# A change to a kernel

A Trainium2 kernel in raw Bass. Each change is traced through the code before it is run; then its result is given, and at the end why.

## The inputs

The reference program's inputs, by name, type and shape:

~~~text
x: float32 [2, 64, 256]
ctx_1024: float32 [2, 1024, 256]
L0_xattn_wq: float32 [1024, 256]
L0_xattn_wk: float32 [256, 256]
L0_xattn_wv: float32 [256, 256]
L0_xattn_wo: float32 [256, 1024]
L0_xattn_q_norm_w: float32 [64]
L0_xattn_k_norm_w: float32 [64]
L0_attn_input_norm_w: float32 [256]
L0_attn_a_log: float32 [256]
L0_attn_c_out: float32 [256]
L0_attn_d_skip: float32 [256]
L0_attn_ff_norm_w: float32 [256]
L0_attn_ff_fc_w: float32 [512, 256]
L0_attn_ff_proj_w: float32 [256, 512]
L0_ffn_router_w: float32 [256, 8]
L0_ffn_router_b: float32 [8]
L0_ffn_W1: float32 [8, 256, 128]
L0_ffn_b1: float32 [8, 128]
L0_ffn_W2: float32 [8, 128, 256]
L0_ffn_b2: float32 [8, 256]
L1_xattn_Wq: float32 [256, 256]
L1_xattn_bq: float32 [256]
L1_xattn_Wk: float32 [256, 256]
L1_xattn_bk: float32 [256]
L1_xattn_Wv: float32 [256, 256]
L1_xattn_bv: float32 [256]
L1_xattn_Wo: float32 [256, 256]
L1_xattn_bo: float32 [256]
L1_attn_Wq: float32 [256, 256]
L1_attn_bq: float32 [256]
L1_attn_Wk: float32 [256, 256]
L1_attn_bk: float32 [256]
L1_attn_Wv: float32 [256, 256]
L1_attn_bv: float32 [256]
L1_attn_Wo: float32 [256, 256]
L1_attn_bo: float32 [256]
L1_ffn_gate_w: float32 [256, 16]
L1_ffn_gate_b: float32 [16]
L1_ffn_shared_wg: float32 [256, 128]
L1_ffn_shared_wu: float32 [256, 128]
L1_ffn_shared_wd: float32 [128, 256]
L1_ffn_experts_wg: float32 [16, 256, 128]
L1_ffn_experts_wu: float32 [16, 256, 128]
L1_ffn_experts_wd: float32 [16, 128, 256]
~~~

## The kernel

This version passes the check below. Parts that the changes do not touch are left out, as marked.

~~~python
from contextlib import ExitStack
import numpy as np
import concourse.bass as bass
from concourse import mybir
ALU = mybir.AluOpType
ACT = mybir.ActivationFunctionType
AX = mybir.AxisListType
F32 = mybir.dt.float32
F32R = mybir.dt.float32r
U32 = mybir.dt.uint32
P = 128
B, T, D = 2, 64, 256
KT = D // P
S = 1024
NKEY = S // P
NCTX = B * NKEY
CHUNK = 512
H0, HK0, D0 = 16, 4, 64
G0 = H0 // HK0
H1, D1 = 16, 16
GRP1 = P // (2 * D1)
TILES = B * H0 // 2
FF = 512
E0, F0 = 8, 128
# ... lines 25 to 31 stand in the diff
ROOTS = ["lnA", "q0", "lnB", "rmB", "rmC", "lnC", "lnD", "lnE", "lnF"]
KEPT = ["lnA", "n2", "lnC", "lnD", "lnE", "lnF"]
TURNS = ["lnA", "normed", "scan_out", "n2", "lnC", "lnD", "lnE", "lnF"]
def nth(order, name):
    return order.index(name) + 1
def offsets(fields):
    at, out = 0, {}
    for name, n in fields:
# ... lines 40 to 45 left out
def build(nc, t):
    with ExitStack() as ctx:
        known = {}
        def sem(name):
            if name not in known:
                known[name] = nc.alloc_semaphore(name=name)
            return known[name]
# ... lines 53 to 60 left out
        def new(name, shape, dt=F32):
            return place(name, shape, dt, region(4 * int(np.prod(shape[1:]))))
        r_ctx = region(4 * 2 * KT * B * S + 4 * 4 * KT * 512)
        ctx_hi = place("ctx_hi", [P, KT, B * S], F32R, r_ctx)
        ctx_lo = place("ctx_lo", [P, KT, B * S], F32R, r_ctx + 4 * KT * B * S)
        r_w = r_ctx + 8 * KT * B * S
        wkv_hi = [place(f"wkv_hi{l}", [P, KT, 512], F32R, r_w + l * 8 * KT * 512) for l in range(2)]
        wkv_lo = [place(f"wkv_lo{l}", [P, KT, 512], F32R, r_w + (2 * l + 1) * 4 * KT * 512) for l in range(2)]
# ... lines 69 to 73 left out
        kstack = place("kstack", [P, 4, B * S], F32R, r_k)
        wdn = place("wdn", [P, E1 + 1, D], F32, r_k)
        vals = new("vals", [P, NCTX, D])
        r_pt = region(4 * 4 * NKEY * 256)
        pt = place("pt", [P, 4, NKEY, 256], F32, r_pt)
        ctx_raw = place("ctx_raw", [P, 4, KT, CHUNK], F32, r_pt)
        wkv_raw = [place(f"wkv_raw{l}", [P, KT, 512], F32, r_pt + 4 * 4 * KT * CHUNK + l * 4 * KT * 512)
# ... lines 81 to 87 left out
        wq0 = place("wq0", [P, KT, H0 * D0], F32, r_p)
        qstack = [new(f"qstack_{x}", [P, B, H0, T], F32R) for x in ("hi", "lo")]
        rw0 = new("rw0", [P, KT, E0])
        b2 = new("b2", [P, D])
        wq1 = new("wq1", [P, KT, D])
# ... lines 93 to 107 stand in the diff
        xs = new("xs", [P, D])
        zn = new("zn", [P, D])
        zT = new("zT", [P, KT, P])
        wide = new("wide", [P, 1024])
        q_sb = place("q_sb", [P, H0, D0], F32, r_p + 4 * KT * H0 * D0)
        qdup0 = [place("qdup0_hi", [P, H0, 2, D0], F32R, r_p),
# ... lines 114 to 121 left out
        scratch = new("scratch", [P, D])
# ... lines 123 to 132 left out
        att_v = att_v_t[:]
        sm = new("sm", [P, 400])
        half = new("half", [P, 16])
        hid = place("hid", [P, 2, 2, P], F32, r_p)
# ... lines 137 to 146 stand in the diff
        def col(name, i):
            at = COL_AT[name][0] + i
            return cols[:, at:at + 1]
        def const(name):
            at, n = CONST_AT[name]
            return consts[:, at:at + n]
        ident = const("ident")
        small = {}
        def s_(name, n=1):
            if name not in small:
                small[name] = (sum(k for _, k in small.values()), n)
                assert sum(k for _, k in small.values()) <= 400
            at, n = small[name]
            return sm[:, at:at + n]
        def then(eng, ins, name, n=1):
            ins.then_inc(sem(name), 1)
            eng.wait_ge(sem(name), n)
        block = ctx.enter_context(nc.Block())
        def loaded(eng, name):
            eng.wait_ge(sem("dma_" + name), 16)
        @block.sync
        def _(sp):
# ... lines 169 to 183 stand in the diff
            load("wq1", wq1[:], t["wq1"])
            load("wo1", wo1[:], t["wo1"])
            load("gw1", gw1[:], t["gw1"])
            sp.wait_ge(sem("pv0"), 4)
            load("fc", fc[:], t["fc"])
# ... lines 189 to 191 left out
            sp.wait_ge(sem("kv_mm1"), NCTX)
# ... lines 193 to 195 left out
            sp.wait_ge(sem("score1"), TILES)
# ... lines 197 to 201 left out
        def _(pool):
            then(pool, pool.memset(half[:], -0.5), "half_set")
            def rsqrt(name, n=1):
                pool.wait_ge(sem("var"), nth(ROOTS, name))
                pool.tensor_tensor(s_(name + "_rs", n), s_(name + "_ve", n), half[:, 0:n],
                                   ALU.pow).then_inc(sem("root"), 1)
            def key_rsqrt(i):
                pool.wait_ge(sem("kvar"), i + 1)
                if i >= 2:
# ... lines 211 to 243 stand in the diff
                pe.wait_ge(sem(f"ksplit{l}"), i + 1)
                if i >= 2:
                    pe.wait_ge(sem(f"kstack{l}"), i - 1)
# ... lines 247 to 255 stand in the diff
                for k in range(KT):
                    mm = pe.transpose(dst_ps[:, k * P:(k + 1) * P], src[:, k * P:(k + 1) * P], ident)
                mm.then_inc(sem("turned"), 1)
            def q_turn(l, part, n):
                slot = 4 * part + n if l == 0 else part
# ... lines 261 to 267 stand in the diff
                                      src.bitcast(F32).rearrange("p x d -> p (x d)"), ident)
# ... lines 269 to 276 stand in the diff
                    pe.wait_ge(sem(f"exp{l}"), i - 1)
                h = 2 * r
                grp = h // 4
                for part in range(2):
                    for c in range(S // 512):
                        mm = pe.matmul(wide_ps[i % 2][:, c * 512:(c + 1) * 512],
# ... lines 283 to 285 left out
                mm.then_inc(sem(f"score{l}"), 1)
            def p_turn(l, i):
                pe.wait_ge(sem(f"norm{l}"), i + 1)
                for hf in range(2):
                    if i >= 1:
                        pe.wait_ge(sem(f"pt_{('even', 'odd')[hf]}{l}"), i)
                    elif l == 0:
                        pe.wait_ge(sem("kstack0"), NCTX)
                    else:
                        pe.wait_ge(sem("kstack1"), NCTX)
                    for j in range(4):
                        kt = 4 * hf + j
                        mm = pe.transpose(tr_ps[hf][:, j * P:(j + 1) * P],
                                          prob[:, i % 3, kt * P:(kt + 1) * P], ident)
                    mm.then_inc(sem(f"p_turn{l}"), 1)
            def pv(l, g):
# ... lines 302 to 305 left out
                elif g == 0:
                    pe.wait_ge(sem(f"v{l}"), NCTX)
                    pe.wait_ge(sem(f"kn{l}"), NCTX)
                b, hf = divmod(g, 2)
                for kt in range(NKEY):
                    v = vals[:, b * NKEY + kt, :]
                    if l == 0:
                        for j in range(2):
                            mm = pe.matmul(pv_ps[g % 2][64 * j:64 * j + 64, 0:256],
# ... lines 315 to 317 left out
                    else:
                        for j in range(4):
                            f = P * hf + 32 * j
                            mm = pe.matmul(pv_ps[g % 2][32 * j:32 * j + 32, 0:P], v[:, f:f + 32],
                                           pt[:, (2 * g + j // 2) % 4, kt, (j % 2) * P:(j % 2 + 1) * P],
                                           start=(kt == 0), stop=(kt == NKEY - 1))
                mm.then_inc(sem(f"pv{l}"), 1)
# ... lines 325 to 332 left out
            def linear(out, lhs, rhs, n):
                for k in range(n):
                    mm = pe.matmul(out, lhs(k), rhs(k), start=(k == 0), stop=(k == n - 1))
# ... lines 336 to 338 left out
            for i in range(2):
                kv_mm(0, i)
            pe.wait_ge(sem("kept"), nth(KEPT, "lnA"))
            loaded(pe, "wq0")
            for n in range(2):
# ... lines 344 to 356 stand in the diff
                if i >= 1:
                    k_turn(1, i - 1)
            pe.wait_ge(sem("pv_read0"), 4)
            loaded(pe, "wo0")
            linear(bank_a[:, 0:D], lambda k: oT[:, k].rearrange("p b t -> p (b t)"),
# ... lines 362 to 369 left out
            pe.wait_ge(sem("kept"), nth(KEPT, "n2"))
            loaded(pe, "fc")
            for j in range(FF // P):
                mm = linear(bank_b[:, j * P:(j + 1) * P], lambda k: fc[:, k, j * P:(j + 1) * P],
                            lambda k: zT[:, k, :], KT)
            mm.then_inc(sem("ff_h"), 1)
# ... lines 376 to 383 left out
            pe.wait_ge(sem("kept"), nth(KEPT, "lnC"))
# ... lines 385 to 388 left out
            for e in range(E0):
                mm = linear((bank_c, bank_d)[e // 4][:, (e % 4) * P:(e % 4 + 1) * P],
                            lambda k: w1[:, k, e * F0:(e + 1) * F0], lambda k: zT[:, k, :], KT)
                if e % 4 == 3:
                    mm.then_inc(sem("moe_h"), 1)
# ... lines 394 to 396 left out
            pe.transpose(bank_a[0:E0, 0:P], s_("route0", E0), ident).then_inc(sem("route_turn"), 1)
# ... lines 398 to 415 left out
            pe.wait_ge(sem("kept"), nth(KEPT, "lnD"))
# ... lines 417 to 429 left out
            pe.wait_ge(sem("kept"), nth(KEPT, "lnE"))
# ... lines 431 to 435 left out
            mm.then_inc(sem("att_qk"), 1)
# ... lines 437 to 439 left out
            linear(bank_a[:, 0:P], lambda k: wide[:, k * P:(k + 1) * P],
                   lambda k: wide[:, (2 + k) * P:(3 + k) * P], KT).then_inc(sem("att_s"), 1)
            pe.wait_ge(sem("att_p"), 1)
            pe.transpose(bank_c[:, 0:P], att_p, ident).then_inc(sem("att_p_turn"), 1)
# ... lines 444 to 447 left out
            mm.then_inc(sem("att_o"), 1)
# ... lines 449 to 452 left out
            pe.wait_ge(sem("kept"), nth(KEPT, "lnF"))
# ... lines 454 to 456 left out
            for n in range(E1 + 3):
                if n <= E1:
# ... lines 459 to 461 left out
                    for gu in range(2):
                        mm = linear(banks[n % 2][:, gu * P:(gu + 1) * P],
                                    lambda k: wgu[:, n, k, gu * F1:(gu + 1) * F1],
                                    lambda k: zT[:, k, :], KT)
                    mm.then_inc(sem("exp_gu"), 1)
                if n >= 2:
# ... lines 468 to 473 left out
                    pe.matmul(banks[2 + m % 2][:, 0:D], hid[:, m % 2, 1, :], wdn[:, m, :],
                              start=True, stop=True).then_inc(sem("exp_dn"), 1)
        @block.scalar
        def _(act):
            def v_copy(i):
# ... lines 479 to 509 stand in the diff
                               tr_ps[0][:].rearrange("p (k q) -> p k q", k=4),
                               ACT.Copy).then_inc(sem(f"pt_even{l}"), 1)
            def attention(l):
                for i in range(TILES + 2):
                    if i < TILES:
# ... lines 515 to 541 stand in the diff
            for e in range(E0):
# ... lines 543 to 550 stand in the diff
                act.activation(att_parts[:, n, :], bank_a[:, 0:P], func,
                               scale=scale).then_inc(sem("att_parts"), 1)
            act.wait_ge(sem("att_nmax"), 1)
            act.activation(att_e, att_theta, ACT.Exp, bias=s_("att_nmax"),
                           accum_out=s_("att_sum")).then_inc(sem("att_exp"), 1)
            act.wait_ge(sem("g_logit"), 1)
            act.activation(s_("g_tanh", E1), s_("g_logit", E1), ACT.Tanh, scale=0.5).then_inc(sem("g_tanh"), 1)
            for n in range(E1 + 1):
# ... lines 559 to 561 left out
                act.activation(hid[:, n % 2, 0, :], banks[n % 2][:, 0:P], ACT.Tanh,
                               scale=0.5).then_inc(sem("exp_tanh"), 1)
        @block.vector
        def _(dve):
            count = [0]
            def link(ins):
                count[0] += 1
                ins.then_inc(sem("dve_link"), 1)
                dve.wait_ge(sem("dve_link"), count[0])
            def layer_norm(name, src):
                link(dve.bn_stats(s_("bn", 6), src))
                link(dve.bn_aggr(s_(name + "_mv", 2), s_("bn", 6)))
                dve.tensor_scalar(s_(name + "_ve"), s_(name + "_mv", 2)[:, 1:2], LN_EPS, None,
                                  ALU.add).then_inc(sem("var"), 1)
                dve.wait_ge(sem("root"), nth(ROOTS, name))
                ins = dve.tensor_scalar(zn[:], src, s_(name + "_mv", 2)[:, 0:1], s_(name + "_rs"),
# ... lines 578 to 582 left out
            def rms(name, src, out, weight):
                link(dve.tensor_tensor_reduce(scratch[:], src, src, 1.0, 0.0, ALU.mult, ALU.add,
                                              s_(name + "_ss")))
                dve.tensor_scalar(s_(name + "_ve"), s_(name + "_ss"), 1.0 / D, RMS_EPS, ALU.mult,
                                  ALU.add).then_inc(sem("var"), 1)
                dve.wait_ge(sem("root"), nth(ROOTS, name))
                return dve.scalar_tensor_tensor(out, src, s_(name + "_rs"), weight, ALU.mult, ALU.mult)
            def keep_turned(name, ps):
# ... lines 591 to 611 stand in the diff
                                            AX.X, ALU.add), "kss", i + 1)
                if i >= 2:
# ... lines 614 to 648 stand in the diff
                dve.tensor_scalar(prob[:, i % 3], prob[:, i % 3], rsum[:, l, i:i + 1], None,
# ... lines 650 to 655 stand in the diff
                                tr_ps[1][:].rearrange("p (k q) -> p k q", k=4)
                                ).then_inc(sem(f"pt_odd{l}"), 1)
            def pv_read(l, g):
                dve.wait_ge(sem(f"pv{l}"), g + 1)
                b, hf = divmod(g, 2)
# ... lines 661 to 664 left out
                else:
                    link(dve.tensor_scalar(scratch[:, 0:T], pv_ps[g % 2][:, 0:T],
                                           const("pairmask")[:, 0:1], None, ALU.mult))
                    dve.scalar_tensor_tensor(oT[:, hf, b, :], pv_ps[g % 2][:, T:2 * T],
                                             const("pairmask")[:, 1:2], scratch[:, 0:T], ALU.mult,
                                             ALU.add).then_inc(sem("pv_read1"), 1)
# ... lines 671 to 688 left out
            def route(name, values, n, factor):
# ... lines 690 to 697 left out
                link(dve.tensor_scalar(s_(name + "_a", n), const("iota")[:, 0:n], at[:, 0:1], w[:, 0:1],
                                       ALU.is_equal, ALU.mult))
                link(dve.tensor_scalar(s_(name + "_b", n), const("iota")[:, 0:n], at[:, 1:2], w[:, 1:2],
                                       ALU.is_equal, ALU.mult))
# ... lines 702 to 746 stand in the diff
            rms("rmB", zn[:], normed, row("inw")).then_inc(sem("turn_in"), 1)
            PAD = T // 2
            then(dve, dve.memset(scan[:].rearrange("p i k b t -> p (i k b) t")[:, :, 0:PAD], 0.0), "scan_zero")
            dve.wait_ge(sem("decay"), 2)
            pw = s_("pow", 12)
# ... lines 752 to 754 left out
            dve.wait_ge(sem("turned"), nth(TURNS, "normed"))
            for k in range(KT):
                src = bank_c[:, k * P:(k + 1) * P].rearrange("p (b t) -> p b t", b=B)
                dve.tensor_copy(scan[:, 0, k, :, PAD:], src).then_inc(sem("scan"), 1)
                dve.tensor_scalar(skip[:, k], src, col("dskip", k), None, ALU.mult).then_inc(sem("skip"), 1)
            for s in range(6):
                for k in range(KT):
                    dve.wait_ge(sem("scan"), 2 * s + k + 1)
                    now, at = scan[:, s % 2, k], PAD - 2 ** s
                    dve.scalar_tensor_tensor(scan[:, (s + 1) % 2, k, :, PAD:], now[:, :, at:at + T],
                                             pw[:, 2 * s + k:2 * s + k + 1], now[:, :, PAD:],
                                             ALU.mult, ALU.add).then_inc(sem("scan"), 1)
            dve.wait_ge(sem("skip"), 2)
            for k in range(KT):
                dve.wait_ge(sem("scan"), 2 * 6 + k + 1)
                ins = dve.scalar_tensor_tensor(
# ... lines 771 to 807 stand in the diff
            for n in range(E0 // 2):
                dve.wait_ge(sem("moe_out"), n + 1)
                for j in range(2):
                    e = 2 * n + j
                    last = e == E0 - 1
                    link(dve.scalar_tensor_tensor(
# ... lines 814 to 831 stand in the diff
                    ps = (bank_a, bank_b)[part][:, n * P:(n + 1) * P].rearrange("p (b t) -> p b t", b=B)
                    for b in range(B):
                        ins = dve.tensor_tensor(
                            qstack[part][:, b, 4 * n:4 * n + 4, :],
                            ps[:, b].unsqueeze(1).to_broadcast([P, 4, T]),
                            const("headmask").unsqueeze(2).to_broadcast([P, 4, T]), ALU.mult)
                ins.then_inc(sem("q_stacked1"), 1)
# ... lines 839 to 843 left out
            for j in range(2 * KT):
                dve.tensor_scalar(wide[:, j * P:(j + 1) * P], bank_b[:, j * P:(j + 1) * P],
                                  col(("abq", "abk")[j // KT], j % KT), None,
                                  ALU.add).then_inc(sem("att_qk_sb"), 1)
# ... lines 848 to 854 left out
            dve.tensor_scalar(s_("att_nmax"), s_("att_max"), -1.0, None, ALU.mult).then_inc(sem("att_nmax"), 1)
            dve.wait_ge(sem("att_exp"), 1)
            link(dve.reciprocal(s_("att_rsum"), s_("att_sum")))
            dve.tensor_scalar(att_p, att_e, s_("att_rsum"), None, ALU.mult).then_inc(sem("att_p"), 1)
            dve.wait_ge(sem("att_p_turn"), 1)
            dve.tensor_copy(att_pT, bank_c[:, 0:P]).then_inc(sem("att_pT"), 1)
            dve.wait_ge(sem("att_o"), 1)
            dve.tensor_copy(zT[:].rearrange("p k n -> p (k n)"), bank_b[:, 0:D]).then_inc(sem("att_oT"), 1)
# ... lines 863 to 867 left out
            dve.tensor_tensor(s_("g_logit", E1), bank_b[:, 0:E1], row("gb"), ALU.add).then_inc(sem("g_logit"), 1)
# ... lines 869 to 872 left out
            for n in range(E1 + 3):
                if n <= E1:
# ... lines 875 to 879 left out
                    dve.tensor_tensor(hid[:, n % 2, 1, :], hid[:, n % 2, 0, :], banks[n % 2][:, P:2 * P],
                                      ALU.mult).then_inc(sem("exp_h"), 1)
                if n >= 2:
                    m = n - 2
                    dve.wait_ge(sem("exp_dn"), m + 1)
                    w = 0.5 if m == 0 else r1[:, m - 1:m]
# ... lines 886 to 892 stand in the diff
    a = {k: np.asarray(v) for k, v in inputs.items()}
    def by_rows(w):
        return w.reshape(-1, P, w.shape[-1]).transpose(1, 0, 2)
    L0, L1, A = "L0_xattn_", "L1_xattn_", "L1_attn_"
    ctxT = a["ctx_1024"].reshape(B * S, D).T.reshape(KT, P, 4, CHUNK).transpose(2, 1, 0, 3)
    wo0 = a[L0 + "wo"].T.reshape(2, 2, G0, D0, D).transpose(0, 2, 1, 3, 4).reshape(H0 * D0, D)
    eye = np.eye(P, dtype=np.float32)
# ... lines 900 to 906 stand in the diff
    }
# ... lines 908 to 914 stand in the diff
    on_p = lambda v: v.reshape(-1, P).T
    cols = {"alog": on_p(a["L0_attn_a_log"]), "cout": on_p(a["L0_attn_c_out"]),
            "dskip": on_p(a["L0_attn_d_skip"]), "b1": a["L0_ffn_b1"].T, "abq": on_p(a[A + "bq"]),
            "abk": on_p(a[A + "bk"])}
    arrays = {
# ... lines 920 to 931 left out
        "wq1": by_rows(a[L1 + "Wq"].T),
        "wo1": by_rows(a[L1 + "Wo"].T),
        "watt": np.stack([by_rows(a[A + n].T) for n in ("Wq", "Wk", "Wv", "Wo")], axis=1),
# ... lines 935 to 940 stand in the diff
    }
    nc = _bacc.Bacc("TRN2", target_bir_lowering=False, num_devices=1)
    fed, t = {}, {}
    for name, v in arrays.items():
        fed["in_" + name] = np.ascontiguousarray(v)
# ... lines 946 to 950 left out
~~~

## The check

Each version is built for the chip and then run in the instruction-level simulator with its race detector on. The run must end, and the outputs must be finite and agree with the reference within bounds. A version can fail by a data race, a semaphore race, a deadlock, NaN or inf, wrong values, a read of memory that it has not written, or a refusal by the build. The simulator fills memory that was never written with NaN and refuses most reads of bytes that still belong to an earlier tile.

## Change 1, to the kernel above

~~~diff
--- before.py
+++ after.py
@@ -25,7 +25,7 @@
 E1, F1 = 16, 128
 LN_EPS, RMS_EPS = 1e-5, 1e-6
 FAR = -1e30
-ROWS = [("qn", D0), ("kn", D0), ("inw", D), ("ffw", D), ("rb", E0), ("kv1b", 2 * D), ("bq1", D),
+ROWS = [("inw", D), ("ffw", D), ("rb", E0), ("kv1b", 2 * D), ("bq1", D),
         ("bo1", D), ("abv", D), ("abo", D), ("gb", E1)]
 COLS = [("alog", KT), ("cout", KT), ("dskip", KT), ("b1", E0), ("abq", KT), ("abk", KT)]
 CONSTS = [("ident", P), ("headmask", GRP1), ("pairmask", 2), ("theta0", P), ("iota", E1)]
@@ -93,15 +93,15 @@
         wo1 = new("wo1", [P, KT, D])
         gw1 = new("gw1", [P, KT, E1])
         rows = new("rows", [P, NROW])
+        qk_w = new("qk_w", [P, 3, D0])
         cols = new("cols", [P, NCOL])
         consts = new("consts", [P, NCONST])
-        ksp = new("ksp", [P, 2, 4, 2, 64], F32R)
-        kn = new("kn", [P, 2, D])
+        ksp = new("ksp", [P, 3, 4, 2, 64], F32R)
+        kn = new("kn", [P, 3, D])
         ksq = new("ksq", [P, 2, D])
         kss = new("kss", [P, 2, 4])
         kvar = new("kvar", [P, 2, 4])
         krs = new("krs", [P, 2, 4])
-        mx = new("mx", [P, 2, TILES])
         nmx = new("nmx", [P, 2, TILES])
         sums = new("sums", [P, 2, TILES])
         rsum = new("rsum", [P, 2, TILES])
@@ -137,10 +137,14 @@
         assert top[0] <= nc.sbuf_usable_end, (top[0], nc.sbuf_usable_end)
         banks = [ctx.enter_context(nc.psum_tensor(f"bank{i}", [P, 512], F32)) for i in range(4)]
         wide_ps = [ctx.enter_context(nc.psum_tensor(f"wide{i}", [P, 1024], F32)) for i in range(2)]
-        kv_ps, tr_ps = banks[0:2], banks[2:4]
+        tr_ps = banks[2:4]
         pv_ps = banks[0:2]
         W0, W1_ = wide_ps[0], wide_ps[1]
         bank_a, bank_b, bank_c, bank_d = W0[:, 0:512], W0[:, 512:1024], W1_[:, 0:512], W1_[:, 512:1024]
+        def kv_bank(l, i):
+            return banks[i % 4] if l == 0 else banks[i % 2]
+        def turn_bank(l, i):
+            return (bank_a, bank_b)[i % 2] if l == 0 else banks[2 + i % 2][:]
         def row(name):
             at, n = ROW_AT[name]
             return rows[:, at:at + n]
@@ -169,15 +173,17 @@
             def load(name, dst, src):
                 sp.dma_start(dst, src).then_inc(sem("dma_" + name), 16)
             load("x", xs[:], t["x"])
-            load("consts", consts[:], t["consts"])
             load("wkv0", wkv_raw[0][:], t["wkv0"])
             load("ctx0", ctx_raw[:, 0], t["ctxT"][0])
+            load("consts", consts[:], t["consts"])
+            load("ctx1", ctx_raw[:, 1], t["ctxT"][1])
             load("wq0", wq0[:], t["wq0"])
-            load("rows", rows[:], t["rows"].partition_broadcast(P))
-            for c in range(1, 4):
-                load(f"ctx{c}", ctx_raw[:, c], t["ctxT"][c])
+            load("qk_w", qk_w[:, 0:2], t["qk_rows"].partition_broadcast(P))
+            load("ctx2", ctx_raw[:, 2], t["ctxT"][2])
+            load("ctx3", ctx_raw[:, 3], t["ctxT"][3])
             load("wkv1", wkv_raw[1][:], t["wkv1"])
             load("cols", cols[:], t["cols"])
+            load("rows", rows[:], t["rows"].partition_broadcast(P))
             load("wo0", wo0[:], t["wo0"])
             load("rw0", rw0[:], t["rw0"])
             load("b2", b2[0:E0, :], t["b2"])
@@ -211,33 +217,74 @@
                     pool.wait_ge(sem("kn0"), i - 1)
                 pool.tensor_tensor(krs[:, i % 2], kvar[:, i % 2], half[:, 0:4],
                                    ALU.pow).then_inc(sem("krs"), 1)
+            def ctx_lo_part(c):
+                c, hf = divmod(c, 2)
+                pool.wait_ge(sem("ctx_hi"), c + 1)
+                n = CHUNK // 2
+                sl = slice(c * CHUNK + hf * n, c * CHUNK + (hf + 1) * n)
+                pool.tensor_tensor(ctx_lo[:, :, sl], ctx_raw[:, c, :, hf * n:(hf + 1) * n],
+                                   ctx_hi[:, :, sl].bitcast(F32), ALU.subtract).then_inc(sem("ctx_lo_pool"), 1)
             rsqrt("lnA")
             key_rsqrt(0)
             key_rsqrt(1)
+            ctx_lo_part(4)
             key_rsqrt(2)
-            rsqrt("q0", 16)
-            for i in range(3, NCTX):
+            key_rsqrt(3)
+            ctx_lo_part(5)
+            key_rsqrt(4)
+            pool.wait_ge(sem("var"), nth(ROOTS, "q0"))
+            for n in range(4):
+                pool.tensor_tensor(s_("q0_rs", 16)[:, 4 * n:4 * n + 4], s_("q0_ve", 16)[:, 4 * n:4 * n + 4],
+                                   half[:, 0:4], ALU.pow).then_inc(sem("q_root"), 1)
+                key_rsqrt(5 + n)
+            ctx_lo_part(6)
+            key_rsqrt(9)
+            ctx_lo_part(7)
+            for i in range(10, NCTX):
                 key_rsqrt(i)
-            for name in ("lnB", "rmB", "rmC", "lnC", "lnD", "lnE", "lnF"):
-                rsqrt(name)
+            pool.wait_ge(sem("wkv_split1"), 1)
+            pool.tensor_tensor(wkv_lo[1][:], wkv_raw[1][:], wkv_hi[1][:].bitcast(F32),
+                               ALU.subtract).then_inc(sem("wkv_split1"), 1)
+            def key_lo(i):
+                pool.wait_ge(sem("khi1"), i + 1)
+                pool.tensor_tensor(ksp[:, i % 3, :, 1, :], kn[:, i % 3].rearrange("p (h d) -> p h d", h=4),
+                                   ksp[:, i % 3, :, 0, :].bitcast(F32), ALU.subtract
+                                   ).then_inc(sem("ksplit1"), 1)
+            rsqrt("lnB")
+            rsqrt("rmB")
+            key_lo(0)
+            rsqrt("rmC")
+            for i in (1, 2, 3):
+                key_lo(i)
+            rsqrt("lnC")
+            for i in range(4, 12):
+                key_lo(i)
+            rsqrt("lnD")
+            for i in range(12, 16):
+                key_lo(i)
+            rsqrt("lnE")
+            rsqrt("lnF")
         @block.tensor
         def _(pe):
             def kv_mm(l, i):
                 c = i // 4
-                if i % 4 == 0 and l == 0:
-                    pe.wait_ge(sem("ctx_split"), 2 * (c + 1))
+                if i % 4 == 0 and l == 0 and c < 2:
+                    pe.wait_ge(sem("ctx_lo_dve"), c + 1)
+                if i % 2 == 0 and l == 0 and c >= 2:
+                    pe.wait_ge(sem("ctx_lo_pool"), i // 2 - 3)
                 if i == 0:
                     pe.wait_ge(sem(f"wkv_split{l}"), 2)
-                if i >= 2:
-                    pe.wait_ge(sem(f"kn{l}"), i - 1)
-                    pe.wait_ge(sem(f"v{l}"), i - 1)
+                ring = (4, 2)[l]
+                if i >= ring:
+                    pe.wait_ge(sem(f"kn{l}"), i - ring + 1)
+                    pe.wait_ge(sem(f"v{l}"), i - ring + 1)
                 elif l == 1:
                     pe.wait_ge(sem("pv_read0"), 4)
                 sl = slice(i * P, (i + 1) * P)
                 parts = [(ctx_hi, wkv_hi[l]), (ctx_lo, wkv_hi[l]), (ctx_hi, wkv_lo[l])]
                 for n, (a, w) in enumerate(parts):
                     for k in range(KT):
-                        mm = pe.matmul(kv_ps[i % 2][:], a[:, k, sl], w[:, k, :],
+                        mm = pe.matmul(kv_bank(l, i)[:], a[:, k, sl], w[:, k, :],
                                        start=(n == 0 and k == 0), stop=(n == 2 and k == KT - 1))
                 mm.then_inc(sem(f"kv_mm{l}"), 1)
             def k_turn(l, i):
@@ -247,9 +294,11 @@
                 elif l == 1:
                     pe.wait_ge(sem("pt_odd0"), TILES)
                     pe.wait_ge(sem("pt_even0"), TILES)
+                elif i == 0:
+                    pe.wait_ge(sem("kept"), nth(KEPT, "lnA"))
                 for h in range(4):
-                    mm = pe.transpose(tr_ps[i % 2][:, h * P:(h + 1) * P],
-                                      ksp[:, i % 2, h].bitcast(F32), ident)
+                    mm = pe.transpose(turn_bank(l, i)[:, h * P:(h + 1) * P],
+                                      ksp[:, i % 3, h].bitcast(F32), ident)
                 mm.then_inc(sem(f"k_turn{l}"), 1)
             def turn(name, src, dst_ps):
                 pe.wait_ge(sem("turn_in"), nth(TURNS, name))
@@ -261,7 +310,7 @@
                 pe.wait_ge(sem(f"q_split{l}"), part + 1)
                 if slot >= 2:
                     pe.wait_ge(sem(f"q_stacked{l}"), slot - 1)
-                dst = W0[:, (slot % 2) * 512:(slot % 2) * 512 + 512]
+                dst = (bank_c, bank_d)[slot % 2] if l == 0 else (bank_a, bank_b)[slot]
                 for j in range(4):
                     src = qdup0[part][:, 4 * n + j] if l == 0 else qdup1[part][:, j]
                     mm = pe.transpose(dst[:, j * P:(j + 1) * P],
@@ -269,8 +318,8 @@
                 mm.then_inc(sem(f"q_turn{l}"), 1)
             def score(l, i):
                 b, r = divmod(i, TILES // B)
-                if i % 8 == 0:
-                    pe.wait_ge(sem(f"kstack{l}"), NKEY * (b + 1))
+                if i == 0:
+                    pe.wait_ge(sem(f"kstack{l}"), NCTX)
                 if i == 0:
                     pe.wait_ge(sem(f"q_stacked{l}"), (8, 2)[l])
                 if i >= 2:
@@ -344,13 +393,14 @@
                 mm = linear(W1_[:, n * 512:(n + 1) * 512], lambda k: zT[:, k, :],
                             lambda k: wq0[:, k, n * 512:(n + 1) * 512], KT)
             mm.then_inc(sem("q0_mm"), 1)
-            for i in range(2, NCTX):
-                kv_mm(0, i)
-                k_turn(0, i - 2)
-                if i >= 8:
-                    q_turn(0, (i - 8) // 4, (i - 8) % 4)
-            k_turn(0, NCTX - 2)
-            k_turn(0, NCTX - 1)
+            for i in range(2, NCTX + 3):
+                if i < NCTX:
+                    kv_mm(0, i)
+                if i >= 3:
+                    k_turn(0, i - 3)
+                if i >= 12 and i < 16:
+                    q_turn(0, (i - 12) // 2, 2 * (i % 2))
+                    q_turn(0, (i - 12) // 2, 2 * (i % 2) + 1)
             attention(0)
             def step1(i):
                 kv_mm(1, i)
@@ -479,31 +529,39 @@
                 act.wait_ge(sem("kv_mm0"), i + 1)
                 if i >= 2:
                     act.wait_ge(sem("kss"), i - 1)
-                act.activation(ksq[:, i % 2], kv_ps[i % 2][:, 0:D], ACT.Square).then_inc(sem("ksq"), 1)
-                act.activation(vals[:, i], kv_ps[i % 2][:, D:2 * D], ACT.Copy).then_inc(sem("v0"), 1)
+                act.activation(ksq[:, i % 2], kv_bank(0, i)[:, 0:D], ACT.Square).then_inc(sem("ksq"), 1)
+                act.activation(vals[:, i], kv_bank(0, i)[:, D:2 * D], ACT.Copy).then_inc(sem("v0"), 1)
+            def k_hi(l, i):
+                act.wait_ge(sem(f"kn{l}"), i + 1)
+                if i >= 3:
+                    act.wait_ge(sem(f"k_turn{l}"), i - 2)
+                act.activation(ksp[:, i % 3, :, 0, :], kn[:, i % 3].rearrange("p (h d) -> p h d", h=4),
+                               ACT.Copy).then_inc(sem(f"khi{l}"), 1)
             def k_stack(l, i):
                 act.wait_ge(sem(f"k_turn{l}"), i + 1)
-                if l == 1 and i == 0:
-                    act.wait_ge(sem("score0"), TILES)
                 act.activation(kstack[:, :, i * P:(i + 1) * P],
-                               tr_ps[i % 2][:].rearrange("p (h k) -> p h k", h=4),
+                               turn_bank(l, i).rearrange("p (h k) -> p h k", h=4),
                                ACT.Copy).then_inc(sem(f"kstack{l}"), 1)
             def q_stack(slot):
                 part, n = divmod(slot, 4)
                 act.wait_ge(sem("q_turn0"), slot + 1)
-                for b in range(B):
-                    src = W0[:, (slot % 2) * 512:(slot % 2) * 512 + 512].rearrange(
-                        "p (h b t) -> p b h t", h=4, b=B)
-                    ins = act.activation(qstack[part][:, b, 4 * n:4 * n + 4, :], src[:, b], ACT.Copy)
-                ins.then_inc(sem("q_stacked0"), 1)
+                act.activation(qstack[part][:, :, 4 * n:4 * n + 4, :],
+                               (bank_c, bank_d)[slot % 2].rearrange("p (h b t) -> p b h t", h=4, b=B),
+                               ACT.Copy).then_inc(sem("q_stacked0"), 1)
+            def ctx_hi_part(c):
+                loaded(act, f"ctx{c}")
+                act.activation(ctx_hi[:, :, c * CHUNK:(c + 1) * CHUNK], ctx_raw[:, c],
+                               ACT.Copy).then_inc(sem("ctx_hi"), 1)
             def exp(l, i):
                 act.wait_ge(sem(f"nmx{l}"), i + 1)
                 if i >= 3:
                     act.wait_ge(sem(f"p_turn{l}"), 2 * (i - 2))
                 act.activation(prob[:, i % 3], wide_ps[i % 2][:], ACT.Exp, bias=nmx[:, l, i:i + 1],
-                               scale=SCALE[l], accum_out=sums[:, l, i:i + 1]).then_inc(sem(f"exp{l}"), 1)
+                               accum_out=sums[:, l, i:i + 1]).then_inc(sem(f"exp{l}"), 1)
             def pt_even(l, i):
                 act.wait_ge(sem(f"p_turn{l}"), 2 * i + 1)
+                if l == 0 and i == 4:
+                    act.wait_ge(sem("wkv_split1"), 2)
                 if i >= 8 and i % 4 == 0:
                     act.wait_ge(sem(f"pv{l}"), i // 4 - 1)
                 act.activation(pt[:, (i // 2) % 4, 0:4, (i % 2) * P:(i % 2 + 1) * P],
@@ -515,27 +573,47 @@
                         exp(l, i)
                     if i >= 2:
                         pt_even(l, i - 2)
+            loaded(act, "wkv0")
+            act.activation(wkv_hi[0][:], wkv_raw[0][:], ACT.Copy).then_inc(sem("wkv_split0"), 1)
+            ctx_hi_part(0)
+            ctx_hi_part(1)
+            for i in range(NCTX + 3):
+                if i < NCTX:
+                    v_copy(i)
+                if 1 <= i <= NCTX:
+                    k_hi(0, i - 1)
+                if i >= 3:
+                    k_stack(0, i - 3)
+                if i == 1:
+                    act.wait_ge(sem("q0_mm"), 1)
+                    act.activation(wide[:], W1_[:], ACT.Square).then_inc(sem("q_sq"), 1)
+                if i == 2:
+                    ctx_hi_part(2)
+                if i == 5:
+                    ctx_hi_part(3)
+                if i == 11:
+                    act.wait_ge(sem("q_ready"), 1)
+                    act.activation(qdup0[0][:], q_sb[:].unsqueeze(2).to_broadcast([P, H0, 2, D0]),
+                                   ACT.Copy).then_inc(sem("q_split0"), 1)
+                if 12 <= i < 16:
+                    q_stack(2 * (i - 12))
+                    q_stack(2 * (i - 12) + 1)
+            loaded(act, "wkv1")
+            act.activation(wkv_hi[1][:], wkv_raw[1][:], ACT.Copy).then_inc(sem("wkv_split1"), 1)
             loaded(act, "cols")
             then(act, act.activation(s_("ea", KT), cols[:, 0:KT], ACT.Exp), "decay")
             act.activation(s_("pow", 12)[:, 0:KT], s_("ea", KT), ACT.Exp, scale=-1.0).then_inc(sem("decay"), 1)
-            for i in range(2):
-                v_copy(i)
-            act.wait_ge(sem("q0_mm"), 1)
-            act.activation(wide[:], W1_[:], ACT.Square).then_inc(sem("q_sq"), 1)
-            for i in range(2, NCTX):
-                v_copy(i)
-                k_stack(0, i - 2)
-                if i >= 8:
-                    q_stack(i - 8)
-            k_stack(0, NCTX - 2)
-            k_stack(0, NCTX - 1)
             attention(0)
+            k_hi(1, 0)
+            k_hi(1, 1)
             k_stack(1, 0)
+            k_hi(1, 2)
             k_stack(1, 1)
             act.wait_ge(sem("ff_h"), 1)
             act.activation(wide[:, 0:FF], bank_b, ACT.Tanh, scale=0.5).then_inc(sem("ff_tanh"), 1)
-            for i in range(2, 6):
-                k_stack(1, i)
+            for i in range(3, 6):
+                k_hi(1, i)
+                k_stack(1, i - 1)
             act.wait_ge(sem("r_nmax"), 1)
             act.activation(s_("r_exp", E0), s_("r_logit", E0), ACT.Exp, bias=s_("r_nmax"),
                            accum_out=s_("r_sum")).then_inc(sem("r_exp"), 1)
@@ -543,8 +621,10 @@
                 act.wait_ge(sem("moe_h"), e // 4 + 1)
                 act.activation(wide[:, e * P:(e + 1) * P], (bank_c, bank_d)[e // 4][:, (e % 4) * P:(e % 4 + 1) * P],
                                ACT.Gelu, bias=col("b1", e)).then_inc(sem("moe_act"), 1)
-            for i in range(6, NCTX):
-                k_stack(1, i)
+            for i in range(6, NCTX + 1):
+                if i < NCTX:
+                    k_hi(1, i)
+                k_stack(1, i - 1)
             attention(1)
             act.wait_ge(sem("att_s"), 1)
             for n, (func, scale) in enumerate(((ACT.Tanh, 0.5), (ACT.Tanh, 1.0), (ACT.Relu, 1.0))):
@@ -591,21 +671,8 @@
                 dve.wait_ge(sem("turned"), nth(TURNS, name))
                 dve.tensor_copy(zT[:].rearrange("p k n -> p (k n)"), ps[:, 0:2 * P]
                                 ).then_inc(sem("kept"), 1)
-            def split(hi, lo, src, name):
-                then(dve, dve.tensor_copy(hi, src), name, split_at[name])
-                split_at[name] += 1
-                then(dve, dve.tensor_tensor(lo, src, hi.bitcast(F32), ALU.subtract), name, split_at[name])
-                split_at[name] += 1
-            split_at = {}
-            def split_ctx(c):
-                split_at.setdefault("ctx_split", 1)
-                loaded(dve, f"ctx{c}")
-                sl = slice(c * CHUNK, (c + 1) * CHUNK)
-                split(ctx_hi[:, :, sl], ctx_lo[:, :, sl], ctx_raw[:, c], "ctx_split")
-            def split_wkv(l):
-                split_at[f"wkv_split{l}"] = 1
-                loaded(dve, f"wkv{l}")
-                split(wkv_hi[l][:], wkv_lo[l][:], wkv_raw[l][:], f"wkv_split{l}")
+            def low(lo, src, hi, name):
+                dve.tensor_tensor(lo, src, hi.bitcast(F32), ALU.subtract).then_inc(sem(name), 1)
             def key_var(i):
                 dve.wait_ge(sem("ksq"), i + 1)
                 then(dve, dve.tensor_reduce(kss[:, i % 2], ksq[:, i % 2].rearrange("p (h d) -> p h d", h=4),
@@ -614,35 +681,33 @@
                     dve.wait_ge(sem("krs"), i - 1)
                 dve.tensor_scalar(kvar[:, i % 2], kss[:, i % 2], 1.0 / D0, RMS_EPS, ALU.mult,
                                   ALU.add).then_inc(sem("kvar"), 1)
-            def key_split(l, i):
-                if i >= 2:
-                    dve.wait_ge(sem(f"k_turn{l}"), i - 1)
-                if l == 0:
-                    dve.wait_ge(sem("krs"), i + 1)
-                    dve.wait_ge(sem("v0"), i + 1)
-                    then(dve, dve.tensor_tensor(
-                        kn[:, i % 2].rearrange("p (h d) -> p h d", h=4),
-                        kv_ps[i % 2][:, 0:D].rearrange("p (h d) -> p h d", h=4),
-                        krs[:, i % 2].unsqueeze(2).to_broadcast([P, 4, D0]), ALU.mult), "kn0", i + 1)
-                else:
-                    dve.wait_ge(sem("kv_mm1"), i + 1)
-                    if i == 0:
-                        loaded(dve, "rows")
-                    then(dve, dve.tensor_tensor(kn[:, i % 2], kv_ps[i % 2][:, 0:D], row("kv1b")[:, 0:D],
-                                                ALU.add), "kn1", i + 1)
-                    if i == 0:
-                        dve.wait_ge(sem("pv0"), 4)
-                    dve.tensor_tensor(vals[:, i], kv_ps[i % 2][:, D:2 * D], row("kv1b")[:, D:2 * D],
-                                      ALU.add).then_inc(sem("v1"), 1)
-                src = kn[:, i % 2].rearrange("p (h d) -> p h d", h=4)
-                link(dve.tensor_copy(ksp[:, i % 2, :, 0, :], src))
-                dve.tensor_tensor(ksp[:, i % 2, :, 1, :], src, ksp[:, i % 2, :, 0, :].bitcast(F32),
-                                  ALU.subtract).then_inc(sem(f"ksplit{l}"), 1)
+            def key_scale(i):
+                dve.wait_ge(sem("krs"), i + 1)
+                dve.wait_ge(sem("v0"), i + 1)
+                dve.tensor_tensor(kn[:, i % 3].rearrange("p (h d) -> p h d", h=4),
+                                  kv_bank(0, i)[:, 0:D].rearrange("p (h d) -> p h d", h=4),
+                                  krs[:, i % 2].unsqueeze(2).to_broadcast([P, 4, D0]),
+                                  ALU.mult).then_inc(sem("kn0"), 1)
+            def key_lo(i):
+                dve.wait_ge(sem("khi0"), i + 1)
+                low(ksp[:, i % 3, :, 1, :], kn[:, i % 3].rearrange("p (h d) -> p h d", h=4),
+                    ksp[:, i % 3, :, 0, :], "ksplit0")
+            def key_bias(i):
+                dve.wait_ge(sem("kv_mm1"), i + 1)
+                if i >= 3:
+                    dve.wait_ge(sem("ksplit1"), i - 2)
+                if i == 0:
+                    loaded(dve, "rows")
+                dve.tensor_tensor(kn[:, i % 3], kv_bank(1, i)[:, 0:D], row("kv1b")[:, 0:D],
+                                  ALU.add).then_inc(sem("kn1"), 1)
+                if i == 0:
+                    dve.wait_ge(sem("pv0"), 4)
+                dve.tensor_tensor(vals[:, i], kv_bank(1, i)[:, D:2 * D], row("kv1b")[:, D:2 * D],
+                                  ALU.add).then_inc(sem("v1"), 1)
             def row_max(l, i):
                 dve.wait_ge(sem(f"score{l}"), i + 1)
-                link(dve.tensor_reduce(mx[:, l, i:i + 1], wide_ps[i % 2][:], AX.X, ALU.max))
-                dve.tensor_scalar(nmx[:, l, i:i + 1], mx[:, l, i:i + 1], -SCALE[l], None,
-                                  ALU.mult).then_inc(sem(f"nmx{l}"), 1)
+                dve.tensor_reduce(nmx[:, l, i:i + 1], wide_ps[i % 2][:], AX.X, ALU.max,
+                                  negate=True).then_inc(sem(f"nmx{l}"), 1)
             def norm(l, i):
                 dve.wait_ge(sem(f"exp{l}"), i + 1)
                 link(dve.reciprocal(rsum[:, l, i:i + 1], sums[:, l, i:i + 1]))
@@ -650,6 +715,8 @@
                                   ALU.mult).then_inc(sem(f"norm{l}"), 1)
             def pt_odd(l, i):
                 dve.wait_ge(sem(f"p_turn{l}"), 2 * i + 2)
+                if l == 0 and i == 4:
+                    dve.wait_ge(sem("wkv_split1"), 2)
                 if i >= 8 and i % 4 == 0:
                     dve.wait_ge(sem(f"pv{l}"), i // 4 - 1)
                 dve.tensor_copy(pt[:, (i // 2) % 4, 4:8, (i % 2) * P:(i % 2 + 1) * P],
@@ -702,45 +769,40 @@
                 then(dve, dve.tensor_tensor(s_(name, n), s_(name + "_a", n), s_(name + "_b", n), ALU.add), name)
             loaded(dve, "x")
             layer_norm("lnA", xs[:])
-            split_wkv(0)
-            split_ctx(0)
-            keep_turned("lnA", bank_a)
-            key_var(0)
-            key_var(1)
-            key_split(0, 0)
-            loaded(dve, "rows")
-            link(dve.tensor_tensor(scratch[:, 0:D0], row("qn"), row("kn"), ALU.mult))
-            split_ctx(1)
-            key_var(2)
-            key_split(0, 1)
-            dve.wait_ge(sem("q_sq"), 1)
-            link(dve.tensor_reduce(s_("q0_ss", 16), wide[:].rearrange("p (h d) -> p h d", h=H0), AX.X, ALU.add))
-            dve.tensor_scalar(s_("q0_ve", 16), s_("q0_ss", 16), 1.0 / D0, RMS_EPS, ALU.mult,
-                              ALU.add).then_inc(sem("var"), 1)
-            key_var(3)
-            key_split(0, 2)
-            split_ctx(2)
-            dve.wait_ge(sem("root"), nth(ROOTS, "q0"))
-            link(dve.tensor_tensor(q_sb[:], W1_[:].rearrange("p (h d) -> p h d", h=H0),
-                                   s_("q0_rs", 16).unsqueeze(2).to_broadcast([P, H0, D0]), ALU.mult))
-            key_var(4)
-            key_split(0, 3)
-            link(dve.tensor_tensor(q_sb[:], q_sb[:],
-                                   scratch[:, 0:D0].unsqueeze(1).to_broadcast([P, H0, D0]), ALU.mult))
-            key_var(5)
-            key_split(0, 4)
-            twice = q_sb[:].unsqueeze(2).to_broadcast([P, H0, 2, D0])
-            then(dve, dve.tensor_copy(qdup0[0][:], twice), "q_split0", 1)
-            split_ctx(3)
-            key_var(6)
-            key_split(0, 5)
-            then(dve, dve.tensor_tensor(qdup0[1][:], twice, qdup0[0][:].bitcast(F32), ALU.subtract),
-                 "q_split0", 2)
-            for i in range(7, NCTX):
-                key_var(i)
-                key_split(0, i - 1)
-            key_split(0, NCTX - 1)
-            split_wkv(1)
+            dve.wait_ge(sem("wkv_split0"), 1)
+            low(wkv_lo[0][:], wkv_raw[0][:], wkv_hi[0][:], "wkv_split0")
+            for c in range(2):
+                dve.wait_ge(sem("ctx_hi"), c + 1)
+                sl = slice(c * CHUNK, (c + 1) * CHUNK)
+                low(ctx_lo[:, :, sl], ctx_raw[:, c], ctx_hi[:, :, sl], "ctx_lo_dve")
+                if c == 0:
+                    keep_turned("lnA", bank_a)
+            for i in range(NCTX + 2):
+                if i < NCTX:
+                    key_var(i)
+                if 1 <= i <= NCTX:
+                    key_scale(i - 1)
+                if i >= 2:
+                    key_lo(i - 2)
+                if i == 3:
+                    dve.wait_ge(sem("q_sq"), 1)
+                    link(dve.tensor_reduce(s_("q0_ss", 16), wide[:].rearrange("p (h d) -> p h d", h=H0),
+                                           AX.X, ALU.add))
+                    dve.tensor_scalar(s_("q0_ve", 16), s_("q0_ss", 16), 1.0 / D0, RMS_EPS, ALU.mult,
+                                      ALU.add).then_inc(sem("var"), 1)
+                if i == 5:
+                    loaded(dve, "qk_w")
+                    link(dve.tensor_tensor(qk_w[:, 2], qk_w[:, 0], qk_w[:, 1], ALU.mult))
+                if i == 9:
+                    dve.wait_ge(sem("q_root"), 4)
+                    link(dve.tensor_tensor(q_sb[:], W1_[:].rearrange("p (h d) -> p h d", h=H0),
+                                           s_("q0_rs", 16).unsqueeze(2).to_broadcast([P, H0, D0]), ALU.mult))
+                if i == 10:
+                    dve.tensor_tensor(q_sb[:], q_sb[:], qk_w[:, 2].unsqueeze(1).to_broadcast([P, H0, D0]),
+                                      ALU.mult).then_inc(sem("q_ready"), 1)
+                if i == 12:
+                    dve.wait_ge(sem("q_split0"), 1)
+                    low(qdup0[1][:], q_sb[:].unsqueeze(2).to_broadcast([P, H0, 2, D0]), qdup0[0][:], "q_split0")
             attention(0)
             residual(bank_a[:, 0:D], "out0_mm")
             layer_norm("lnB", xs[:])
@@ -771,37 +833,37 @@
                     scan_out[:, k * P:(k + 1) * P].rearrange("p (b t) -> p b t", b=B), scan[:, 0, k, :, PAD:],
                     col("cout", k), skip[:, k], ALU.mult, ALU.add)
             ins.then_inc(sem("turn_in"), 1)
-            key_split(1, 0)
+            key_bias(0)
             dve.wait_ge(sem("turned"), nth(TURNS, "scan_out"))
             link(dve.tensor_tensor(x1[:], zn[:], bank_a[:, 0:D], ALU.add))
             rms("rmC", x1[:], normed, row("ffw")).then_inc(sem("turn_in"), 1)
-            key_split(1, 1)
+            key_bias(1)
             keep_turned("n2", bank_c)
-            key_split(1, 2)
+            key_bias(2)
             dve.wait_ge(sem("ff_tanh"), 1)
             dve.scalar_tensor_tensor(wide[:, 0:FF], wide[:, 0:FF], 1.0, bank_b, ALU.add,
                                      ALU.mult).then_inc(sem("ff_act"), 1)
             link(dve.tensor_tensor(acc[:], xs[:], x1[:], ALU.add))
-            key_split(1, 3)
+            key_bias(3)
             dve.wait_ge(sem("ff_out"), 1)
             link(dve.scalar_tensor_tensor(xs[:], bank_d[:, 0:D], 0.5, acc[:], ALU.mult, ALU.add))
             layer_norm("lnC", xs[:])
-            key_split(1, 4)
+            key_bias(4)
             keep_turned("lnC", bank_a)
-            key_split(1, 5)
+            key_bias(5)
             dve.wait_ge(sem("router_mm"), 1)
             link(dve.tensor_tensor(s_("r_logit", E0), bank_b[:, 0:E0], row("rb"), ALU.add))
             link(dve.max(s_("r_top", 8), s_("r_logit", E0)))
             dve.tensor_scalar(s_("r_nmax"), s_("r_top", 8)[:, 0:1], -1.0, None, ALU.mult).then_inc(sem("r_nmax"), 1)
-            key_split(1, 6)
+            key_bias(6)
             dve.wait_ge(sem("r_exp"), 1)
             link(dve.reciprocal(s_("r_rsum"), s_("r_sum")))
             link(dve.tensor_scalar(s_("r_p", E0), s_("r_exp", E0), s_("r_rsum"), None, ALU.mult))
             route("route0", s_("r_p", E0), E0, 1.0)
-            key_split(1, 7)
+            key_bias(7)
             dve.wait_ge(sem("route_turn"), 1)
             dve.tensor_copy(routeT[0:E0, :], bank_a[0:E0, 0:P]).then_inc(sem("routeT"), 1)
-            key_split(1, 8)
+            key_bias(8)
             dve.wait_ge(sem("moe_b2"), 1)
             then(dve, dve.tensor_tensor(acc[:], xs[:], bank_b[:, 0:D], ALU.add), "moe_acc")
             r0 = s_("route0", E0)
@@ -814,18 +876,18 @@
                         (xs if last else acc)[:], (bank_a, bank_b, bank_c, bank_d)[n][:, j * D:(j + 1) * D],
                         r0[:, e:e + 1], acc[:], ALU.mult, ALU.add))
                 if n < 3:
-                    key_split(1, 9 + n)
+                    key_bias(9 + n)
             layer_norm("lnD", xs[:])
-            key_split(1, 12)
+            key_bias(12)
             keep_turned("lnD", bank_a)
-            key_split(1, 13)
+            key_bias(13)
             dve.wait_ge(sem("q1_mm"), 1)
             link(dve.tensor_tensor(acc[:], bank_b[:, 0:D], row("bq1"), ALU.add))
             twice = acc[:].rearrange("p (g d) -> p g d", g=4).unsqueeze(2).to_broadcast([P, 4, 2, 64])
             then(dve, dve.tensor_copy(qdup1[0][:], twice), "q_split1", 1)
             dve.tensor_tensor(qdup1[1][:], twice, qdup1[0][:].bitcast(F32), ALU.subtract).then_inc(sem("q_split1"), 1)
-            key_split(1, 14)
-            key_split(1, 15)
+            key_bias(14)
+            key_bias(15)
             for part in range(2):
                 dve.wait_ge(sem("q_turn1"), part + 1)
                 for n in range(4):
@@ -886,7 +948,6 @@
                     then(dve, dve.scalar_tensor_tensor(acc[:], banks[2 + m % 2][:, 0:D], w, acc[:],
                                                        ALU.mult, ALU.add), "exp_sum", m + 1)
             dve.tensor_copy(xs[:], acc[:]).then_inc(sem("x_final"), 1)
-SCALE = (1.0, 0.25)
 def kernel(**inputs):
     import concourse.bacc as _bacc
     from concourse.bass_utils import run_bass_kernel_spmd as _run
@@ -900,7 +961,7 @@
     p = np.arange(P)
     consts = {
         "ident": eye,
-        "headmask": ((p % 64) // D1)[:, None] == np.arange(GRP1)[None, :],
+        "headmask": (((p % 64) // D1)[:, None] == np.arange(GRP1)[None, :]) / 4.0,
         "pairmask": ((p % 32) // D1)[:, None] == np.arange(2)[None, :],
         "theta0": np.where((p // T)[:, None] == (p // T)[None, :], 0.6, FAR),
         "iota": np.tile(np.arange(E1), (P, 1)),
@@ -908,7 +969,7 @@
     f = "L1_ffn_"
     gu = np.concatenate([np.concatenate([a[f + "shared_wg"][None], a[f + "experts_wg"]]),
                          np.concatenate([a[f + "shared_wu"][None], a[f + "experts_wu"]])], axis=2)
-    rows = {"qn": a[L0 + "q_norm_w"], "kn": a[L0 + "k_norm_w"], "inw": a["L0_attn_input_norm_w"],
+    rows = {"inw": a["L0_attn_input_norm_w"],
             "ffw": a["L0_attn_ff_norm_w"], "rb": a["L0_ffn_router_b"],
             "kv1b": np.concatenate([a[L1 + "bk"], a[L1 + "bv"]]), "bq1": a[L1 + "bq"],
             "bo1": a[L1 + "bo"], "abv": a[A + "bv"], "abo": a[A + "bo"], "gb": a[f + "gate_b"]}
@@ -935,6 +996,7 @@
         "gw1": by_rows(a[f + "gate_w"]),
         "wgu": gu.reshape(E1 + 1, KT, P, 2 * F1).transpose(2, 0, 1, 3),
         "wdn": np.concatenate([a[f + "shared_wd"][None], a[f + "experts_wd"]]).transpose(1, 0, 2),
+        "qk_rows": np.concatenate([a[L0 + "q_norm_w"], a[L0 + "k_norm_w"]]),
         "rows": np.concatenate([rows[n] for n, _ in ROWS]),
         "cols": np.concatenate([cols[n] for n, _ in COLS], axis=1),
         "consts": np.concatenate([consts[n].astype(np.float32) for n, _ in CONSTS], axis=1),
~~~

### Trace

1. The diff, hunk by hunk.
 - ROWS drops `qn` and `kn`. New `qk_w` [P,3,D0]. `ksp` and `kn` go to 3 slots. `mx` is gone.
 - PSUM: `kv_bank` gives a 4-bank ring for layer 0 and 2 banks for layer 1. `turn_bank` uses bank_a/bank_b for layer 0 and banks 2/3 for layer 1.
 - Loads are reordered, with `qk_w` added.
 - Pool: `ctx_lo_part`, four `q_root` pows in place of `rsqrt("q0", 16)`, the low part of wkv1, and layer-1 `key_lo`.
 - PE: new waits `ctx_lo_dve`, `ctx_lo_pool`, a ring depth, k_turn lagging by 3, q_turn at trips 12 to 15 into bank_c/bank_d.
 - Scalar: high parts by Copy (`ctx_hi`, `khi`, `wkv_split`, `q_split0`), `q_stack` in one instruction, exp without scale.
 - Vector: `low`, `key_scale`, `key_lo`, `key_bias`, a negated row max, waits on `wkv_split1` before pt, a new prologue.
 - Host: headmask divided by 4, `qk_rows` added, SCALE removed.

2. Context split. Scalar raises `ctx_hi` for c=0,1 before its loop, c=2 at trip 2, c=3 at trip 5. Vector makes the low parts of 0 and 1. Pool parts 4..7 are the two halves of chunks 2 and 3, 256 columns each, which is two key tiles. PE waits `i // 2 - 3`: i=8 gives 1, i=10 gives 2, i=12 gives 3, i=14 gives 4. Each value matches its half, and tiles 0 to 7 wait `c + 1` on `ctx_lo_dve`.

3. Can Pool block at `ctx_lo_part(4)`? It needs `ctx_hi` 3, after Scalar's trip 2: `v_copy(2)` wants `kss` 1, and `k_hi(0,1)` wants `kn0` 2, which wants `krs` 2. Pool has already issued `key_rsqrt(0)` and `key_rsqrt(1)`. Scalar's trip 1 also needs `q0_mm`, and PE gets there after `kept` 1, which Vector raises after its chunk-0 low part. No cycle. Part 6 needs `ctx_hi` 4 from trip 5, and Pool is then past key 8.

4. Layer-0 key rings. Trip j on Vector: `key_var(j)`, `key_scale(j-1)`, `key_lo(j-2)`. `key_scale(4)` overwrites kn slot 1, last holding key 1; `key_lo(1)` had waited `khi0` 2 two trips before, so Scalar's read is finished. `k_hi(0,3)` waits `k_turn0` 1 before overwriting ksp slot 0. `krs[i % 2]` is rewritten after `kn0` i-1, so key i-2 was scaled. `kv_mm(0,4)` waits `kn0` 1 and `v0` 1: bank 0 was read by both engines. At the end, `kv_mm(0,15)` waits 12, covering key 11 in bank 3. The rings hold.

5. Turn banks. `k_turn(0,0)` writes bank_a after `kept` for lnA, so the Vector read of bank_a is over. q sits in bank_c/bank_d until Vector's trip 9. `q_turn` at PE trip 12 waits `q_split0` 1, raised by Scalar at trip 11 after `q_ready`, itself raised at Vector's trip 10 after the linked read of W1_. PE trip 14 wants `q_split0` 2, from Vector's trip 12, which first waits 1. The two increments are ordered: no semaphore race. Slots: trip 12 takes 0,1, trip 13 2,3, trip 15 of part 1 takes 6,7; `q_stacked0` ends at 8, as `score` expects.

6. q root inside layer 0. Vector raises `var` to 2 at trip 3. Pool, after `key_rsqrt(4)` (kvar 5, trip 4), waits `nth(ROOTS, "q0")` = 2, then emits four pows, each `.then_inc(sem("q_root"), 1)`, interleaved with keys 5 to 8. Vector at trip 9 first needs `krs` 9 for `key_scale(8)`, then `q_root` 4. Both are reachable.

7. pt overlay. A pt slot is 8*256*4 = 8192 bytes. ctx_raw covers 0 to 16384 (slots 0 and 1), wkv_raw0 16384 to 20480, wkv_raw1 20480 to 24576, all of slot 2. Slot 2 is first written at i=4, when both pt writers wait `wkv_split1` 2. Scalar raises it to 1 before attention and Pool to 2 after reading raw1. Pool's ctx_raw reads are ordered through `ctx_lo_pool`, PE and `kstack0`. Closed.

8. Attention 0. `p_turn` first writes banks 2/3 after `kstack0` 16, which follows every `kn0` and `v0`. Scores write bank_a..bank_d after `kstack0` 16 and `q_stacked0` 8. The row max negates and layer-0 scale was 1.0; for layer 1 the 0.25 moves into headmask, exact for a power of two. Values are consistent. Whether the reduce's `negate=True` builds: the Trainium skill does not say.

9. The removed `rsqrt("q0", 16)` also carried an increment of `root`. Who waits on `root` by position? `layer_norm` and `rms` both do `dve.wait_ge(sem("root"), nth(ROOTS, name))`. `ROOTS = ["lnA", "q0", "lnB", "rmB", ...]` lies outside the diff and still holds `q0`, so `nth(ROOTS, "lnB")` = 3.

10. Counting `root` increments after the change. `rsqrt("lnA")` makes 1. `key_rsqrt` raises `krs`. The q pows raise `q_root`. `rsqrt("lnB")` waits `var` 3, which is met (lnA 1, q0 2, lnB 3), and raises `root` to 2. Next on Pool is `rsqrt("rmB")`, waiting `var` 4.

11. Vector after attention 0: `residual(...)`, then `layer_norm("lnB", xs[:])`: it raises `var` to 3 and waits `root` 3. The value is 2. `var` 4 comes only from `rms("rmB", ...)`, later on the same Vector queue. Pool waits for Vector and Vector for Pool. Does another printed line raise `root`? Only the one inside `rsqrt` does, and the Pool program is printed whole. The former q0 wait on `root` became `q_root`, which confirms that the second increment was moved away.

12. Remaining places. Pool's layer-1 `key_lo(0)` sits behind `rsqrt("rmB")` and `k_hi(1,0)` waits for `kn1` from `key_bias(0)`, after lnB on Vector; these engines block too, adding nothing that could free it. Net SBUF growth is about 3 KiB (ksp 2048, kn 1024, qk_w 768, less 512 and 128); the total cannot be formed because regions are left out.

13. Weighing. The layer-0 phase closes for races, bank sharing and order. The `root` count, one short from lnB onward, is met on every schedule and before any output. A refusal over `negate` or space is only possible. The forecast is a hang at Vector's lnB wait, `root` 2 against 3.

Verdict before the run: it deadlocks (chance of passing: 3 in 100).

### Result

The version deadlocked.

~~~text
DeadlockException: Deadlock detected!
simulate(): machine quiescent with 45 timeline(s) still parked — deadlock:
  core 0 I-142: parked on SemWait { wait: SyncWait { sync_type: semaphore, id: 123, ant_name: Some("kv_mm1"), wait_mode: sem_ge_imm, wait_value: Some(16), wait_reg: None }, receive_overhead_ns: 0 }
  core 0 I-2036: parked on SemWait { wait: SyncWait { sync_type: semaphore, id: 166, ant_name: Some("kn1"), wait_mode: sem_ge_imm, wait_value: Some(1), wait_reg: None }, receive_overhead_ns: 8 }
  core 0 I-220: parked on SemWait { wait: SyncWait { sync_type: semaphore, id: 132, ant_name: Some("var"), wait_mode: sem_ge_imm, wait_value: Some(4), wait_reg: None }, receive_overhead_ns: 35 }
[cut]
~~~

## Trying a fix

Steps 9 to 11 of the trace found this fault. The message's wait for `var` 4 is Pool's `rsqrt("rmB")`. The listed waits `kn1` 1 and `kv_mm1` 16 concern layer-1 key work, which follows Vector's blocked lnB. A repair must restore one `root` increment for `q0`.

~~~diff
--- before.py
+++ after.py
@@ -236,5 +236,5 @@
             for n in range(4):
                 pool.tensor_tensor(s_("q0_rs", 16)[:, 4 * n:4 * n + 4], s_("q0_ve", 16)[:, 4 * n:4 * n + 4],
-                                   half[:, 0:4], ALU.pow).then_inc(sem("q_root"), 1)
+                                   half[:, 0:4], ALU.pow).then_inc(sem("root" if n == 3 else "q_root"), 1)
                 key_rsqrt(5 + n)
             ctx_lo_part(6)
@@ -795,5 +795,6 @@
                     link(dve.tensor_tensor(qk_w[:, 2], qk_w[:, 0], qk_w[:, 1], ALU.mult))
                 if i == 9:
-                    dve.wait_ge(sem("q_root"), 4)
+                    dve.wait_ge(sem("q_root"), 3)
+                    dve.wait_ge(sem("root"), nth(ROOTS, "q0"))
                     link(dve.tensor_tensor(q_sb[:], W1_[:].rearrange("p (h d) -> p h d", h=H0),
                                            s_("q0_rs", 16).unsqueeze(2).to_broadcast([P, H0, D0]), ALU.mult))
~~~

The fourth pow now raises `root` to 2, so lnB reaches 3 and later positions match. Vector still waits for all four quarters: three through `q_root`, the last through `root`. No memory or semaphore is added. The main remaining risk is layer 1: Scalar's `k_hi(1, 6)` stands behind the expert activations, and the left-out Tensor lines might need its result earlier. The printed order makes a pass likely. Chance of passing: 84 in 100.

The patched version passed the check.

The run confirms that every wait is now met and the outputs are within bounds; the patched version was not run on a chip. The patch cures the fault: the fourth pow supplies the missing `root` increment, and Vector still waits for all four quarters. It gives up no overlap. A separate list for positions on `root`, without `"q0"`, is another place to mend, so the sentence that a repair must restore the increment was too strict. The forecast's doubt about the left-out Tensor lines did not come true.

## Why change 1 failed

The rule comes from the code: a wait for `nth(ROOTS, name)` means what it should only if the increments up to and including that name's number exactly its position in the list; here each name is meant to give one. Before the change `rsqrt("q0", 16)` did this for `root`, as one instruction with one increment, while its variance did so for `var`. A chip would hang as well (not run), since the wait can never be satisfied.

The trace in hindsight. The forecast of a hang was right, and steps 9 to 11 decided it. Step 12's growth recounts as 2048 + 1024 + 768 - 512 - 128 = 3200 bytes, the 512 being the 128 floats that `rows` loses. The doubts of steps 8 and 12 about `negate=True` and space are settled by the first run: this version was built and simulated. The patched version, which leaves those lines alone, also settles the values of step 8. Its pass bears out step 13's judgement that the layer-0 phase closes.

To carry over. When a change moves one increment of a shared semaphore to a new name, recount every wait whose value is a position in a list such as `ROOTS`, including lists and waits outside the diff.
